# A change to a kernel

A Trainium2 kernel in raw Bass. Each change is traced through the code before it is run; then its result is given, and at the end why.

## The inputs

From the reference program:

~~~python
kernel_name = 'mk_decoder_postln_d1_seqx_r4_0fdf3f'
~~~

The reference program's inputs, by name, type and shape:

~~~text
x: float32 [8, 512, 256]
ctx_512: float32 [8, 1024, 128]
L0_attn_W_qkv: float32 [256, 3072]
L0_attn_RF: float32 [16, 64, 64]
L0_attn_W_out: float32 [1024, 256]
L0_attn_b_out: float32 [256]
L0_xattn_Wk: float32 [256, 256]
L0_xattn_bk: float32 [256]
L0_xattn_Wq: float32 [256, 256]
L0_xattn_bq: float32 [256]
L0_xattn_Wv: float32 [256, 256]
L0_xattn_bv: float32 [256]
L0_xattn_Wck: float32 [128, 256]
L0_xattn_bck: float32 [256]
L0_xattn_Wcq: float32 [256, 256]
L0_xattn_bcq: float32 [256]
L0_xattn_Wcv: float32 [128, 256]
L0_xattn_bcv: float32 [256]
L0_xattn_Wp: float32 [256, 256]
L0_xattn_bp: float32 [256]
L0_ffn_gate_w: float32 [8, 256]
L0_ffn_gate_b: float32 [8]
L0_ffn_w1: float32 [8, 1024, 256]
L0_ffn_b1: float32 [8, 1024]
L0_ffn_w2: float32 [8, 256, 1024]
L0_ffn_b2: float32 [8, 256]
~~~

## The kernel

This version passes the check below. Parts that the changes do not touch are left out, as marked.

~~~python
import numpy as np
import concourse.bass as bass
from concourse import mybir
from contextlib import ExitStack
F32 = mybir.dt.float32
F32R = mybir.dt.float32r
BF16 = mybir.dt.bfloat16
I32 = mybir.dt.int32
U32 = mybir.dt.uint32
ALU = mybir.AluOpType
ACT = mybir.ActivationFunctionType
AX = mybir.AxisListType
P = 128
B, T, C = 8, 512, 256
NT = T // P
KC = C // P
# ... lines 17 to 24 left out
E, HID = 8, 1024
NHC = HID // P
LN_EPS = 1e-5
STAB = 1e-6
SCALE = float(1.0 / np.sqrt(XD))
# ... lines 30 to 36 left out
JOBS = [("kf2", "D"), ("kf3", "D"), ("g0", "A"), ("ksum", "D"), ("norm", "D"),
# ... lines 38 to 43 left out
NQF = 4
NJ = len(JOBS)
JN = {name: n for n, (name, _) in enumerate(JOBS)}
ACT_AT = {name: sum(w in "AB" for _, w in JOBS[:n + 1]) for n, (name, w) in enumerate(JOBS)}
DVE_AT = {name: sum(w in "DB" for _, w in JOBS[:n + 1]) for n, (name, w) in enumerate(JOBS)}
N_ACT, N_DVE = ACT_AT["gate"], DVE_AT["gate"]
STAGED = {"kc0": (0, 0, ("qc1", "q1")), "kc1": (1, 0, ("q0", "k1")), "qc0": (0, 0, ("kc0",)), "q0": (1, 0, ("kc1",)),
          "k0": (0, T, ("kc0",)), "qc1": (0, 0, ("qc0",)), "q1": (0, T, ("k0",)), "k1": (1, T, ("kc1",))}
LAST_STAGED = ("q0", "qc1", "q1", "k1")
ST = {n: 16 * (2 if n[0] == "q" else 1) for n in STAGED}
HB = 2
PAIRS = XH // HB
SLOTS = 5
EARLY = 2
SLOT_LOADS = [sum(p % SLOTS == i for p in range(PAIRS)) for i in range(SLOTS)]
BANK = 512
MAX_SELF = [[(3, 0)], [(2, 0), (0, 384)], [(1, 0)]]
EXP_SELF = [[(0, 0)], [(1, 0), (3, 384)], [(2, 0)]]
NSELF = len(EXP_SELF)
NU = NSELF + NTC
E_COLS = [512, 512, 256] + [BANK] * NTC
NMU = 2 * NT + len(MAX_SELF)
MBANKS = 3
MAXES = NMU * HB
ERING = 4
AHEAD = 6
ROW_AFTER = 4
LAG = 2
def heads_order():
    maxima = []
    for p in range(PAIRS):
        maxima += [("max", p, m) for m in range(MAXES)]
    for p in range(PAIRS):
        at = maxima.index(("max", p, MAXES - 1)) + 1 + (ROW_AFTER if p + 1 < PAIRS else 0)
        maxima.insert(at, ("row", p, 0))
    first = maxima.index(("row", 0, 0)) + 1 + (AHEAD - ROW_AFTER)
    order, maxima = maxima[:first], maxima[first:]
    for p in range(PAIRS):
        for n in range(NU):
            order.append(("exp", p, n))
            if n == LAG + 1 and p:
                order.append(("turn", p - 1, 0))
            some = HB + (n == NU - 1)
            order += maxima[:some]
            maxima = maxima[some:]
            if n >= LAG or p:
                order.append(("weigh", *divmod(p * NU + n - LAG, NU)))
            if n == LAG - 1 and p:
                order.append(("keep", p - 1, 0))
    assert not maxima
    return order + [("weigh", PAIRS - 1, NU - LAG + n) for n in range(LAG)] + [("keep", PAIRS - 1, 0), ("turn", PAIRS - 1, 0)]
ORDER = heads_order()
RING = [e for e in ORDER if e[0] in ("max", "row", "turn")]
RING_AT = {e: n for n, e in enumerate(RING)}
# ... lines 98 to 104 stand in the diff
MAXT = B * T // TILE
# ... lines 106 to 112 stand in the diff
            tri_d, iota_d, number_d, out, nb=B):
    x2d = nc.dram_tensor("x2d", [B * T, C], F32, kind="Internal").ap()
    xs = nc.dram_tensor("xs", [NTILE, TILE, CR], F32, kind="Internal").ap()
    with nc.sbuf_tensor("onehot", [P, B * NT, E], F32) as onehot:
        attentions(nc, x, xT, ctxT, wqkT, wv_l, rf, w_out, b_out, wk, bk, wq, bq, wv, bv, wck, bck,
                   wcq, bcq, wcv, bcv, wp, bp, gate_wT, gate_b, ident_d, mask_qk, mask_kq, sel_d, fold_d,
                   onehot, x2d.rearrange("(b t) c -> b t c", b=B), xs, nb)
        experts(nc, onehot, x2d, xs, w1T, b1p, w2T, b2, ident_d, tri_d, iota_d, number_d, out)
def attentions(nc, x, xT, ctxT, wqkT, wv_l, rf, w_out, b_out, wk, bk, wq, bq, wv, bv, wck, bck,
               wcq, bcq, wcv, bcv, wp, bp, gate_wT, gate_b, ident_d, mask_qk, mask_kq, sel_d, fold_d,
               onehot, x2d, xs, nb):
    scr_k = {name: nc.dram_tensor(f"scr_{name}", [PAIRS, HB, XD, 2, w], F32, kind="Internal").ap()
             for name, w in (("k", T), ("kc", TC_))}
    scr_q = {name: nc.dram_tensor(f"scr_{name}", [PAIRS, HB, XD, 2, 2, T], F32, kind="Internal").ap()
             for name in ("q", "qc")}
    ctx = ExitStack()
    with ctx:
        def sb(name, shape, dt=F32):
            return ctx.enter_context(nc.sbuf_tensor(name, shape, dt))
        def sem(name):
            return ctx.enter_context(nc.semaphore(name))
        ident = sb("ident", [P, P])
        iden2 = sb("iden2", [P, 2, P], BF16)
        mqk2 = sb("mqk2", [P, 2, P], BF16)
        sel = sb("sel", [P, NPAIR, P], F32R)
        lowrow = sb("lowrow", [P, 1])
        rowno = sb("rowno", [P, 1], I32)
        rowin = sb("rowin", [P, 1], I32)
        onescol = sb("onescol", [P, 1])
        wqf = sb("wqf", [P, KC, LR])
        wkf = sb("wkf", [P, KC, LR])
        wvl = sb("wvl", [P, KC, LR])
        wo = sb("wo", [P, NPAIR, C])
        wq_s = sb("wq_s", [P, KC, C])
        wk_s = sb("wk_s", [P, KC, C])
        wcq_s = sb("wcq_s", [P, KC, C])
        wv_s = sb("wv_s", [P, KC, C])
        wp_s = sb("wp_s", [P, KC, C])
        wck_s = sb("wck_s", [P, C])
        wcv_s = sb("wcv_s", [P, C])
        gw_s = sb("gw_s", [P, KC, E])
        bias_c = sb("bias_c", [P, 4, KC])
        bo_bc = sb("bo_bc", [P, C])
        bp_bc = sb("bp_bc", [P, C])
        bv_bc = sb("bv_bc", [P, C])
        bcv_bc = sb("bcv_bc", [P, C])
        gb_bc = sb("gb_bc", [P, E])
        rank8 = sb("rank8", [P, E])
        x_s = sb("x_s", [P, NT, C])
        xT_s = sb("xT_s", [P, KC, T])
        ctxT_s = sb("ctxT_s", [P, TC_])
        with nc.sbuf_tensor("big_a", [P, NPAIR * T], F32) as big_a, \
                nc.sbuf_tensor("big_b", [P, NT * LR], F32) as big_b, \
                nc.sbuf_tensor("big_c", [P, NTC * XH * ZW], F32) as big_c:
# ... lines 167 to 175 left out
        g_s = big_c[:, 0:KC * LR].rearrange("p (k r) -> p k r", k=KC)
        m_s = big_c[:, KC * LR:KC * LR + NPAIR * C].rearrange("p (j c) -> p j c", j=NPAIR)
# ... lines 178 to 192 left out
        with nc.sbuf_tensor("x1T", [P, KC, T], F32) as x1T:
# ... lines 194 to 209 left out
        lg = sb("lg", [P, NT, E])
        lmax = sb("lmax", [P, NT])
        lw = sb("lw", [P, NT, E])
# ... lines 213 to 231 left out
        s_ln = sem("s_ln")
# ... lines 233 to 244 left out
        s_past = sem("s_past")
# ... lines 246 to 248 left out
        s_pace = sem("s_pace")
# ... lines 250 to 257 left out
        blank = x1[:].rearrange("p i c -> p (i c)")[:, 0:BLANKS * CR]
        NZ = NTILE * TILE // (P * BLANKS)
        assert NZ * P * BLANKS == NTILE * TILE
        @block.sync
        def _(sp):
# ... lines 263 to 292 left out
            for dst, src in ((bo_bc, b_out), (bp_bc, bp), (bv_bc, bv), (bcv_bc, bcv), (gb_bc, gate_b)):
                const(dst[:], src.rearrange("(a c) -> a c", a=1).broadcast_to([P, dst.shape[1]]))
# ... lines 295 to 301 left out
            for n in range(NZ):
                sp.dma_start(xs_flat[:, n * BLANKS * CR:(n + 1) * BLANKS * CR], blank).then_inc(s_blank, 16)
# ... lines 304 to 316 left out
            def stored(b, names):
                for n in names:
                    sp.wait_ge(s_st[n], cur(b, ST[n], ST[n]))
                    sp.sem_inc(s_pace, 1)
            def free_slot(b, p):
                if p >= SLOTS:
                    sp.wait_ge(s_sc, cur(b, NEXP, (p - SLOTS + 1) * NU))
                    sp.sem_inc(s_pace, 1)
                if p == SLOTS - 1:
                    sp.wait_ge(s_tile, cur(b, NJ, JN["v"] + 1))
                    sp.sem_inc(s_pace, 1)
            def load_keys(name, p, at, done):
                src = scr_k[name][p].rearrange("a r w t -> (a r w) t")
                rows, cols = src.shape
                sp.dma_start(hk[p % SLOTS][:, at:at + cols].bitcast(F32),
                             src.unsqueeze(1).broadcast_to([rows, 2, cols])).then_inc(done, 16)
# ... lines 333 to 342 left out
            with sp.Fori(0, nb) as b:
# ... lines 344 to 350 left out
                sp.sem_inc(s_pace, 1)
# ... lines 352 to 359 left out
                sp.sem_inc(s_pace, 1)
                following = sp.snap((b + 1) % nb)
                for p in range(EARLY, PAIRS):
# ... lines 363 to 369 left out
                    if p == PAIRS // 2 - 1:
                        sp.wait_ge(s_xb, cur(b, 2, 1))
                        sp.sem_inc(s_pace, 1)
                        sp.wait_ge(s_tile, cur(b, NJ, JN["v"] + 1))
                        sp.sem_inc(s_pace, 1)
                        load_x(following)
                sp.wait_ge(s_ln, cur(b, 2, 2))
                sp.sem_inc(s_pace, 1)
# ... lines 378 to 382 left out
        def _(pool):
# ... lines 384 to 386 left out
            nc.gpsimd.iota(rowno[:], [[0, 1]], base=0, channel_multiplier=1).then_inc(s_rows, 1)
# ... lines 388 to 390 left out
            with pool.Fori(0, nb) as b:
                pool.wait_ge(s_x, (b + 1) * 48)
                pool.wait_ge(s_dve, cur(b, N_DVE, DVE_AT["proj1"] - N_DVE))
                for i in range(NT):
                    last = nc.gpsimd.tensor_tensor(xb[:, i, :], x_s[:, i, :], bo_bc[:], ALU.add)
                last.then_inc(s_xb, 1)
                pool.wait_ge(s_dve, cur(b, N_DVE, DVE_AT["kf1"] - N_DVE))
                nc.gpsimd.tensor_tensor(psum01, phik[:, 0, :], phik[:, 1, :], ALU.add).then_inc(s_psum, 1)
                pool.wait_ge(s_dve, cur(b, N_DVE, DVE_AT["kf3"]))
                nc.gpsimd.tensor_tensor(psum23, phik[:, 2, :], phik[:, 3, :], ALU.add).then_inc(s_psum, 1)
                pool.wait_ge(s_psum, cur(b, 3, 2))
                nc.gpsimd.tensor_tensor(psum01, psum01, psum23, ALU.add).then_inc(s_psum, 1)
                pool.wait_ge(s_tile, cur(b, NJ, JN["attn1"] + 1))
                pool.sem_inc(s_past, 1)
                nc.gpsimd.memset(vca[:, :, :, XD:ZW], 1.0).then_inc(s_vone, 1)
                pool.wait_ge(s_ln, cur(b, 2, 1))
                for i in range(NT):
                    last = nc.gpsimd.tensor_tensor(xb[:, i, :], x1[:, i, :], bp_bc[:], ALU.add)
                last.then_inc(s_xb, 1)
                for p in range(PAIRS):
                    for n in range(NSELF):
                        k = p * NU + n
                        pool.wait_ge(s_exp, cur(b, NEXP, k + 1))
                        pool.sem_inc(s_past, 1)
# ... lines 415 to 420 left out
        def _(pe):
            mm, tr = nc.tensor.matmul, nc.tensor.transpose
# ... lines 423 to 428 left out
            for n in range(4):
                q, c = n // 2, n % 2
                for j in range(NPAIR):
                    last = mm(ps[n][:, j * P:(j + 1) * P], wqkT_s[:, q * NPAIR + j, c * P:(c + 1) * P],
                              rfbd[:, j, :], start=True, stop=True)
                last.then_inc(s_wprod, 1)
            def job(b, name, fill, act=None, dve=None):
# ... lines 436 to 438 left out
                former, who = JOBS[prev]
                a = [ACT_AT[former] - back * N_ACT] if who == "A" else []
                d = [DVE_AT[former] - back * N_DVE] if who != "A" else []
# ... lines 442 to 448 left out
            def ring_slot(b, entry):
                n = RING_AT[entry]
                if n >= MBANKS:
                    kind, p, _ = former = RING[n - MBANKS]
                    if kind == "row":
                        pe.wait_ge(s_mrow, cur(b, PAIRS, p + 1))
                    else:
                        pe.wait_ge(s_red, cur(b, NRED, RED_AT[former]))
                return mbank[n % MBANKS]
            def max_unit(b, p, m):
# ... lines 459 to 465 left out
                if n >= 2 * NT:
                    for t, col in MAX_SELF[n - 2 * NT]:
                        w = (t + 1) * P
                        mm(pb[:, col:col + w], hq[i][at, t * P:(t + 1) * P], hk[i][at, 0:w], start=True, stop=False)
                        for half in range(2):
                            last = mm(pb[:, col + w - P:col + w], iden2[at, half, :], mqk2[at, half, :],
                                      start=False, stop=half == 1)
                else:
                    t, half = divmod(n, 2)
                    last = mm(pb, hq[i][at, T + t * P:T + (t + 1) * P],
# ... lines 476 to 483 left out
            def exp_scores(b, p, n):
# ... lines 485 to 491 left out
                neg = [minus[at, w:w + 1].broadcast_to([HROW, P]) for at in rows]
                if n < NSELF:
                    for j, col in EXP_SELF[n]:
                        w = T - j * P
                        for a, at in enumerate(rows):
                            mm(pb[a][:, col:col + w], hk[i][at, j * P:(j + 1) * P], hq[i][at, j * P:T],
                               start=True, stop=False)
                        for a, at in enumerate(rows):
                            last = mm(pb[a][:, col:col + w], neg[a], mrow[p % 2][at, j * P:T], start=False, stop=True)
                else:
                    j = n - NSELF
                    for a, at in enumerate(rows):
                        mm(pb[a], hk[i][at, T + j * P:T + (j + 1) * P], hq[i][at, T:2 * T], start=True, stop=False)
                    for a, at in enumerate(rows):
                        last = mm(pb[a], neg[a], mrow[p % 2][at, :], start=False, stop=True)
                last.then_inc(s_sc, 1)
            def weigh(b, p, n):
# ... lines 509 to 518 left out
                for j, col in (EXP_SELF[n] if own else [(n - NSELF, 0)]):
                    first = j if own else 0
                    for f in range(2):
# ... lines 522 to 524 left out
                        for a in range(HB):
# ... lines 526 to 530 left out
                            last = mm(z[row:row + ZW, (2 - len(tiles)) * P:2 * P], (va if own else vca)[:, j, p * HB + a, :], weights,
# ... lines 532 to 541 left out
            def qfeat(i):
                def fill(t):
                    for a in range(2):
                        j = 2 * i + a
                        for c in range(KC):
                            last = mm(t[:, a * T:(a + 1) * T], wqf[:, c, j * P:(j + 1) * P],
                                      xT_s[:, c, :], start=c == 0, stop=c == KC - 1)
                    return last
                return fill
            def kfeat(i):
                def fill(t):
                    for half in range(2):
                        for c in range(KC):
                            last = mm(t[:, half * 512:(half + 1) * 512], xT_s[:, c, i * P:(i + 1) * P],
                                      wkf[:, c, half * 512:(half + 1) * 512], start=c == 0, stop=c == KC - 1)
# ... lines 557 to 573 left out
            with pe.Fori(0, nb) as b:
                for i in range(2, NT):
                    job(b, f"kf{i}", kfeat(i))
                def gprod(m):
                    def fill(t):
                        for half in range(2):
                            for i in range(NT):
                                last = mm(t[:, half * 512:(half + 1) * 512], x_s[:, i, m * P:(m + 1) * P],
# ... lines 582 to 585 left out
                def fsum(t):
                    for j in range(NPAIR):
                        last = mm(t[:, j:j + 1], psum01[:, j * P:(j + 1) * P], onescol[:], start=True, stop=True)
# ... lines 589 to 591 left out
                def normprod(t):
                    for j in range(NPAIR):
                        q = j % NQ * QUAD
                        last = mm(t[q:q + QUAD, 0:T], ksbd[:, j * QUAD:(j + 1) * QUAD], phiq[:, j, :],
# ... lines 596 to 600 left out
                def kvprod(t):
                    for j in range(NPAIR):
                        for c in range(KC):
                            last = mm(t[:, j * P:(j + 1) * P], wvl[:, c, j * P:(j + 1) * P],
                                      g_s[:, c, j * P:(j + 1) * P], start=c == 0, stop=c == KC - 1)
                    return last
                def kcprod(m):
                    def fill(t):
                        for half in range(2):
                            last = mm(t[:, half * 512:(half + 1) * 512], wck_s[:, m * P:(m + 1) * P],
# ... lines 611 to 615 left out
                def mprod(k):
                    def fill(t):
                        for a in range(4):
                            j = 4 * k + a
                            last = mm(t[:, a * C:(a + 1) * C], kvbd[:, j, :], wo[:, j, :], start=True, stop=True)
                        return last
                    return fill
                def spread(k):
                    def fill(t):
                        for a in range(2):
                            last = mm(t[:, a * T:(a + 1) * T], sel[:, 2 * k + a, :], rT[:], start=True, stop=True)
# ... lines 627 to 634 left out
                def attn(half):
                    def fill(t):
                        for a in range(2):
                            i = 2 * half + a
                            for j in range(NPAIR):
                                last = mm(t[:, a * C:(a + 1) * C], phiq[:, j, i * P:(i + 1) * P], m_s[:, j, :],
# ... lines 641 to 645 left out
                def vcprod(k):
                    def fill(t):
                        for a in range(4):
                            last = mm(t[:, a * C:(a + 1) * C], ctxT_s[:, (4 * k + a) * P:(4 * k + a + 1) * P],
# ... lines 650 to 655 left out
                def turn(src):
                    def fill(t):
                        for c in range(KC):
# ... lines 659 to 662 left out
                pe.wait_ge(s_ln, cur(b, 2, 1))
                job(b, "x1T", turn(x1))
                def proj(w, m):
                    def fill(t):
                        for c in range(KC):
                            last = mm(t[:, 0:T], w[:, c, m * P:(m + 1) * P], x1T[:, c, :],
                                      start=c == 0, stop=c == KC - 1)
                        return last
                    return fill
                def rows(src, w, tiles=range(NT)):
                    def fill(t):
                        for n, i in enumerate(tiles):
                            for c in range(KC):
                                last = mm(t[:, n * C:(n + 1) * C], src[:, c, i * P:(i + 1) * P], w[:, c, :],
                                          start=c == 0, stop=c == KC - 1)
# ... lines 678 to 704 left out
                pe.wait_ge(s_ln, cur(b, 2, 2))
                job(b, "x2T", turn(x1))
                job(b, "kf1", kfeat(1))
                def gate(t):
                    for i in range(NT):
                        for c in range(KC):
                            last = mm(t[:, i * E:(i + 1) * E], x1T[:, c, i * P:(i + 1) * P], gw_s[:, c, :],
                                      start=c == 0, stop=c == KC - 1)
# ... lines 713 to 715 left out
        def _(act):
# ... lines 717 to 720 left out
            def relu_q(i, t):
                nc.scalar.activation(phiq[:, 2 * i:2 * i + 2, :], t[:].rearrange("p (a t) -> p a t", a=2),
                                     ACT.Relu).then_inc(s_act, 1)
# ... lines 724 to 728 left out
            with act.Fori(0, nb) as b:
# ... lines 730 to 733 left out
                nc.scalar.activation(g_s[:, 0, :], t[:], ACT.Copy).then_inc(s_act, 1)
                def high_part(name, bias_n, m, w):
# ... lines 736 to 739 left out
                    nc.scalar.activation(stage[:, stg, 0, at:at + w], t[:, 0:w], ACT.Identity,
                                         bias=bias_c[:, bias_n, m:m + 1]).then_inc(s_act, 1)
# ... lines 742 to 745 left out
                nc.scalar.activation(kvbd[0:LD, :, 0:LD], tv[0:LD, :, 0:LD], ACT.Copy)
                nc.scalar.activation(kvbd[LD:P, :, LD:P], tv[LD:P, :, LD:P], ACT.Copy).then_inc(s_act, 1)
                for k in range(2):
                    t = full(f"m{k}")
                    nc.scalar.activation(m_s[:, 4 * k:4 * k + 4, :], t[:].rearrange("p (a c) -> p a c", a=4),
                                         ACT.Copy).then_inc(s_act, 1)
                high_part("kc1", 1, 1, TC_)
                t = full("x1T")
                nc.scalar.activation(x1T[:], t[:].rearrange("p (c t) -> p c t", c=KC), ACT.Copy).then_inc(s_act, 1)
# ... lines 755 to 758 left out
                def maxima_rows(p):
# ... lines 760 to 763 left out
                    nc.scalar.activation(mrow[p % 2][:], mbank[n % MBANKS], ACT.Copy).then_inc(s_mrow, 1)
# ... lines 765 to 771 left out
                def keep(p):
# ... lines 773 to 775 left out
                    nc.scalar.activation(zk[:].rearrange("p w t -> p (w t)"), zbank, ACT.Copy).then_inc(s_keep, 1)
# ... lines 777 to 784 left out
                nc.scalar.activation(yT_s, t[:].rearrange("p (c t) -> p c t", c=KC), ACT.Copy).then_inc(s_act, 1)
# ... lines 786 to 788 left out
                nc.scalar.activation(x1T[:], t[:].rearrange("p (c t) -> p c t", c=KC), ACT.Copy).then_inc(s_act, 1)
        @block.vector
        def _(dve):
# ... lines 792 to 795 left out
            dve.sem_inc(s_ln, 2)
# ... lines 797 to 808 left out
            for e in range(E):
                v.memset(rank8[:, e:e + 1], float(E - e))
            v.memset(zk[:], 0.0).then_inc(s_setup, 1)
            dve.wait_ge(s_setup, 1)
            for n in range(BLANKS):
                last = v.memset(blank[:, n * CR + C:(n + 1) * CR], NOBODY)
            last.then_inc(s_setup, 1)
            for n, w in enumerate((wqf, wkf)):
                for c in range(KC):
# ... lines 818 to 840 left out
            with dve.Fori(0, nb) as b:
                def step(ins):
                    steps[0] += 1
                    ins.then_inc(s_dstep, 1)
                    dve.wait_ge(s_dstep, b * NSTEP + steps[0])
# ... lines 846 to 859 left out
                step(v.tensor_scalar(den[:], t[:, 0:T], STAB, None, ALU.add))
                step(v.reciprocal(den[:], den[:]))
                step(v.tensor_copy(rhi[:], den[:]))
                v.scalar_tensor_tensor(rT[:], rhi[:].bitcast(F32), lowrow[:, 0:1], den[:], ALU.mult, ALU.add).then_inc(s_dve, 1)
                t = full("g1")
                v.tensor_copy(g_s[:, 1, :], t[:]).then_inc(s_dve, 1)
                def low_part(name, bias_n, m, w):
# ... lines 867 to 869 left out
                    for c in range(0, w, 512):
                        last = v.scalar_tensor_tensor(stage[:, stg, 1, at + c:at + c + 512], t[:, c:c + 512],
                                                      bias_c[:, bias_n, m:m + 1],
                                                      stage[:, stg, 0, at + c:at + c + 512].bitcast(F32), ALU.add, ALU.subtract)
# ... lines 874 to 879 left out
                def residual(name, half):
                    t = full(name)
                    i = slice(2 * half, 2 * half + 2)
                    v.tensor_tensor(r_s[:, i, :], t[:, 0:2 * C].rearrange("p (i c) -> p i c", i=2), xb[:, i, :],
                                    ALU.add).then_inc(s_dve, 1)
# ... lines 885 to 887 left out
                    step(last)
                def layer_norm():
                    layer_norm_steps(v, step, r_s, x1, stats, mv, nwt, nwi, s_ln)
# ... lines 891 to 896 left out
                for k in range(2):
                    t = full(f"vc{k}")
                    for a in range(4):
                        last = v.tensor_tensor(vca[:, 4 * k + a, :, 0:XD],
                                               t[:, a * C:(a + 1) * C].rearrange("p (h d) -> p h d", h=XH),
                                               bcv_bc[:].rearrange("p (h d) -> p h d", h=XH), ALU.add)
# ... lines 903 to 909 left out
                for i in range(NT):
                    last = v.tensor_tensor(va[:, i, :, 0:XD],
                                           t[:, i * C:(i + 1) * C].rearrange("p (h d) -> p h d", h=XH),
                                           bv_bc[:].rearrange("p (h d) -> p h d", h=XH), ALU.add)
# ... lines 914 to 934 left out
                def results(p):
# ... lines 936 to 938 left out
                    step(v.reciprocal(rec[:], tv[:, :, XD]))
                    v.tensor_tensor(yn[:], tv[:, :, 0:XD], rec[:].unsqueeze(2).broadcast_to([P, 2 * NT * HB, XD]),
# ... lines 941 to 943 left out
                    v.tensor_tensor(y_s[:, :, p * HB * XD:(p + 1) * HB * XD], rows[:, 0], rows[:, 1], ALU.add).then_inc(s_ys, 1)
# ... lines 945 to 959 left out
                step(v.tensor_tensor(lg[:], t[:, 0:NT * E].rearrange("p (i e) -> p i e", i=NT),
                                     gb_bc[:].unsqueeze(1).broadcast_to([P, NT, E]), ALU.add))
                step(v.reduce_max(lmax[:], lg[:], AX.X))
                step(v.tensor_tensor(lw[:], lg[:], lmax[:].unsqueeze(2).broadcast_to([P, NT, E]), ALU.is_ge))
                step(v.tensor_tensor(lw[:], lw[:], rank8[:].unsqueeze(1).broadcast_to([P, NT, E]), ALU.mult))
                step(v.reduce_max(lmax[:], lw[:], AX.X))
                v.tensor_tensor(onehot[:, bass.ds(b * NT, NT), :], lw[:],
                                lmax[:].unsqueeze(2).broadcast_to([P, NT, E]), ALU.is_equal).then_inc(s_dve, 1)
            assert steps[0] == NSTEP, steps[0]
def layer_norm_steps(v, step, src, dst, stats, mv, nwt, nwi, done, n=NT):
    even, odd = stats[:, :, 1:3], stats[:, :, 4:6]
    v.tensor_tensor(mv[:, 0:2, :].rearrange("p w i -> p i w"), even, odd, ALU.add)
    step(v.tensor_tensor(mv[:, 2, :], stats[:, :, 1], stats[:, :, 4], ALU.subtract))
    v.tensor_scalar(mv[:, 0, :], mv[:, 0, :], 0.5, None, ALU.mult)
    v.tensor_scalar(mv[:, 1, :], mv[:, 1, :], 1.0 / C, LN_EPS, ALU.mult, ALU.add)
    step(v.scalar_tensor_tensor(mv[:, 3, :], mv[:, 2, :], 0.25, mv[:, 2, :], ALU.mult, ALU.mult))
    ve = nwt[:, 0, :]
    step(v.tensor_tensor(ve, mv[:, 1, :], mv[:, 3, :], ALU.add))
    step(v.tensor_scalar(nwi[:, 0, :], ve.bitcast(I32), 1, None, ALU.logical_shift_right))
    step(v.tensor_scalar(nwi[:, 1, :], nwi[:, 0, :], -1.0, float(0x5F3759DF), ALU.mult, ALU.add))
    y0 = nwi[:, 1, :].bitcast(F32)
    for k in range(3):
        a, t2, y1 = nwt[:, 1, :], nwt[:, 2, :], nwt[:, 3 + k % 2, :]
        step(v.scalar_tensor_tensor(a, y0, -0.5, y0, ALU.mult, ALU.mult))
        step(v.tensor_tensor(t2, a, ve, ALU.mult))
        step(v.scalar_tensor_tensor(y1, t2, 1.5, y0, ALU.add, ALU.mult))
        y0 = y1
    for i in range(n):
        last = v.tensor_scalar(dst[:, i, :], src[:, i, :], mv[:, 0, i:i + 1], y0[:, i:i + 1],
                               ALU.subtract, ALU.mult)
    last.then_inc(done, 1)
def experts(nc, onehot, x2d, xs, w1T, b1p, w2T, b2, ident_d, tri_d, iota_d, number_d, out):
    ctx = ExitStack()
    with ctx:
        def sb(name, shape, dt=F32):
            return ctx.enter_context(nc.sbuf_tensor(name, shape, dt))
        def sem(name):
            return ctx.enter_context(nc.semaphore(name))
        J = B * NT
        ident = sb("e_ident", [P, P])
        tri = sb("tri", [P, P])
        ones = sb("ones", [P, P])
        iota = sb("iota", [P, J])
        number = sb("number", [P, J])
        x2s = sb("x2s", [P, J, CR])
        within = sb("within", [P, J, E])
        cnt = sb("cnt", [P, J, E])
        cum = [sb(f"cum{i}", [P, J, E]) for i in range(2)]
        big = sb("big", [P, E, MAXT])
        mt = sb("mt", [P, MAXT])
        tiles = sb("tiles", [P, E])
        st = [sb(f"st{i}", [P, E]) for i in range(2)]
        eidf = sb("eidf", [P, NTILE])
        eidc = sb("eidc", [P, NTILE, E])
        eid = sb("eid", [P, NTILE], I32)
# ... lines 1015 to 1023 stand in the diff
        xinT = [sb(f"xinT{i}", [P, KC, TILE]) for i in range(2)]
        hT = [sb(f"hT{i}", [P, NHC, TILE]) for i in range(2)]
        yr = sb("yr", [P, TH, C])
        yo = [sb(f"yo{i}", [P, TH, C]) for i in range(2)]
        stats = sb("e_stats", [P, TH, 6])
        mv = sb("e_mv", [P, 4, TH])
        nwt = sb("e_nwt", [P, 5, TH])
        nwi = sb("e_nwi", [P, 2, TH], I32)
# ... lines 1032 to 1038 stand in the diff
        s_x2 = sem("e_x2")
        s_one = sem("e_ones")
        s_cnt = sem("e_cnt")
        s_step = sem("e_step")
# ... lines 1043 to 1048 stand in the diff
        s_base = sem("e_base")
        s_h = sem("e_h")
        s_ha = sem("e_ha")
        s_y = sem("e_y")
        s_yr = sem("e_yr")
        s_ln = sem("e_ln")
# ... lines 1055 to 1062 stand in the diff
                sp.dma_start(dst[:], src).then_inc(s_c, 16)
# ... lines 1064 to 1078 stand in the diff
            load_rows(0, 0)
# ... lines 1080 to 1093 stand in the diff
        @block.gpsimd
        def _(pool):
            pool.wait_ge(s_x2, 16 * B)
            pool.wait_ge(s_route, 1)
            xs_rows = xs.rearrange("t r c -> (t r) c")
            for j in range(J):
                nc.gpsimd.indirect_dma_start(
                    xs_rows, bass.IndirectOffsetOnAxis(slot[:, j:j + 1], 0), x2s[:, j, :], None,
                    bounds_check=NTILE * TILE - 1).then_inc(s_xs, 16)
# ... lines 1103 to 1128 stand in the diff
        def _(pe):
            mm, tr = nc.tensor.matmul, nc.tensor.transpose
# ... lines 1131 to 1138 stand in the diff
                for k in range(KC):
                    for n in range(TH):
                        last = tr(px[:, k * TILE + n * P:k * TILE + (n + 1) * P], xin[i][:, n, k * P:(k + 1) * P], ident[:])
# ... lines 1142 to 1157 stand in the diff
                    pe.wait_ge(s_in[1 - i], tt * IN_DMA + (i + 1) * IN_DMA)
# ... lines 1159 to 1168 stand in the diff
                for i in range(2):
                    tile(tt, i)
            tile(NTILE // 2, 0, False)
        @block.scalar
# ... lines 1173 to 1188 stand in the diff
                    copy_turned(1 - i)
            with act.Fori(0, NTILE // 2) as tt:
                for i in range(2):
                    tile(tt, i)
            tile(NTILE // 2, 0, False)
        @block.vector
        def _(dve):
            v = nc.vector
            steps = [0]
            def step(ins):
                steps[0] += 1
                ins.then_inc(s_step, 1)
                dve.wait_ge(s_step, steps[0])
            v.memset(ones[:], 1.0).then_inc(s_one, 1)
            dve.wait_ge(s_c, 64)
# ... lines 1204 to 1211 stand in the diff
                v.tensor_copy(dst[:, 0:k, :], src[:, 0:k, :])
                step(v.tensor_tensor(dst[:, k:J, :], src[:, k:J, :], src[:, 0:J - k, :], ALU.add))
                src, k, n = dst, 2 * k, n + 1
            total, other = src, cum[n % 2]
            step(v.tensor_tensor(big[:], mt[:].unsqueeze(1).broadcast_to([P, E, MAXT]),
                                 total[:, J - 1, :].unsqueeze(2).broadcast_to([P, E, MAXT]), ALU.is_lt))
            step(v.reduce_sum(tiles[:], big[:], AX.X))
            step(v.memset(st[0][:, 0:1], 0.0))
            step(v.tensor_copy(st[0][:, 1:E], tiles[:, 0:E - 1]))
            src, k, n = st[0], 1, 1
            while k < E:
                dst = st[n % 2]
                v.tensor_copy(dst[:, 0:k], src[:, 0:k])
                step(v.tensor_tensor(dst[:, k:E], src[:, k:E], src[:, 0:E - k], ALU.add))
                src, k, n = dst, 2 * k, n + 1
            first, firstrow = src, st[n % 2]
            step(v.tensor_scalar(firstrow[:], first[:], float(TILE), None, ALU.mult))
            step(v.tensor_tensor(other[:], total[:], cnt[:], ALU.subtract))
            step(v.tensor_tensor(other[:], other[:], within[:], ALU.add))
            step(v.tensor_tensor(other[:], other[:], firstrow[:].unsqueeze(1).broadcast_to([P, J, E]), ALU.add))
# ... lines 1232 to 1238 stand in the diff
            dve.sem_inc(s_yr, 2)
            routed = steps[0]
            steps[0] = 0
            dve.wait_ge(s_route, 2)
            def tile(tt, i):
                def tile_step(ins):
                    steps[0] += 1
                    ins.then_inc(s_step, 1)
                    dve.wait_ge(s_step, tt * E_STEPS + (routed + steps[0]))
                dve.wait_ge(s_y, tt * 2 + (i + 2))
                dve.wait_ge(s_base, tt * 2 + (i + 2))
                v.tensor_tensor(yr[:], py[i][:, :, 0:C], base[i][:], ALU.add).then_inc(s_yr, 1)
                dve.wait_ge(s_yr, tt * 2 + (i + 3))
                for n in range(TH):
                    last = v.bn_stats(stats[:, n, :], yr[:, n, :])
                tile_step(last)
                dve.wait_ge(s_sent, tt * 2 + (i + 1))
                layer_norm_steps(v, tile_step, yr, yo[i], stats, mv, nwt, nwi, s_ln, TH)
                dve.wait_ge(s_ln, tt * 2 + (i + 1))
            with dve.Fori(0, NTILE // 2) as tt:
                for i in range(2):
                    tile(tt, i)
            assert steps[0] == E_STEPS, steps[0]
            steps[0] = 0
            tile(NTILE // 2, 0)
_ORDER = ("x xT ctxT wqkT wv_l rf w_out b_out wk bk wq bq wv bv wck bck wcq bcq wcv bcv wp bp "
          "gate_wT gate_b w1T b1p w2T b2 ident mask_qk mask_kq sel fold tri iota number").split()
def kernel(**inputs):
    from concourse import bacc as _bacc
    from concourse.bass_utils import run_bass_kernel_spmd as _run
    d = {k: np.asarray(v) for k, v in inputs.items()}
    c = np.ascontiguousarray
    w_qkv = d["L0_attn_W_qkv"]
    a = {
        "x": d["x"], "xT": c(d["x"].transpose(0, 2, 1)), "ctxT": c(d["ctx_512"].transpose(0, 2, 1)),
        "wqkT": c(w_qkv[:, :2 * LR].T), "wv_l": c(w_qkv[:, 2 * LR:]), "rf": d["L0_attn_RF"],
        "w_out": d["L0_attn_W_out"], "b_out": d["L0_attn_b_out"],
        "gate_wT": c(d["L0_ffn_gate_w"].T), "gate_b": d["L0_ffn_gate_b"],
        "w1T": c(d["L0_ffn_w1"].transpose(0, 2, 1)),
        "b1p": c(d["L0_ffn_b1"].reshape(E, NHC, P).transpose(0, 2, 1)),
        "w2T": c(d["L0_ffn_w2"].transpose(0, 2, 1)), "b2": d["L0_ffn_b2"],
    }
    for n in ("k", "q", "v", "ck", "cq", "cv", "p"):
        a["w" + n], a["b" + n] = d["L0_xattn_W" + n], d["L0_xattn_b" + n]
    at = np.arange(P)
    a["ident"] = np.eye(P, dtype=np.float32)
    a["mask_qk"] = np.where(at[None, :] <= at[:, None], 0, NEG).astype(np.float32)
    a["mask_kq"] = np.where(at[:, None] <= at[None, :], 0, NEG).astype(np.float32)
    a["sel"] = np.zeros((3 * LH, NPAIR, P), np.float32)
    for h in range(LH):
        a["sel"][[h, 2 * LH + h], h // 2, h % 2 * LD:(h % 2 + 1) * LD] = 1
    a["fold"] = np.zeros((P, P), np.float32)
    for q in range(HG):
        for d in range(VW):
            a["fold"][q * HP + d, q * RW + d % RW] = 1
    a["tri"] = (at[:, None] < at[None, :]).astype(np.float32)
    a["iota"] = np.ascontiguousarray(np.broadcast_to(np.arange(B * NT, dtype=np.float32), (P, B * NT)))
    a["number"] = a["iota"] * P + at[:, None].astype(np.float32)
    nc = _bacc.Bacc("TRN2", target_bir_lowering=False, num_devices=1)
    arrays, args = {}, []
    for name in _ORDER:
        arrays[f"in_{name}"] = c(a[name])
        args.append(nc.dram_tensor(f"in_{name}", a[name].shape, mybir.dt.from_np(a[name].dtype), kind="ExternalInput").ap())
    args.append(nc.dram_tensor("out_0", (B, T, C), F32, kind="ExternalOutput").ap())
    decoder(nc, *args)
    r = _run(nc, [arrays], core_ids=[0])
    return r.results[0]["out_0"]
~~~

## The check

Each version is built for the chip and then run in the instruction-level simulator with its race detector on. The run must end, and the outputs must be finite and agree with the reference within bounds. A version can fail by a data race, a semaphore race, a deadlock, NaN or inf, wrong values, a read of memory that it has not written, or a refusal by the build. The simulator fills memory that was never written with NaN and refuses most reads of bytes that still belong to an earlier tile. The race detector takes semaphore waits and drains, with what follows from them, as order. Queue order serves between TensorE's matmuls and transposes, except in the row-tile case below; on another engine it does not order a compute instruction's write after an earlier compute instruction's read, whatever the distance. It also counts as data races, when nothing orders them, two engines on one PSUM bank and 32-partition quadrant, reads included; two matmuls from different row tiles of one tiling mode into one bank and quadrant; and two Pool instructions in which different Q7 cores both read or both write the same 16 partitions, the cores being counted from each operand's start partition. A wait on an engine's compute instruction covers its earlier compute instructions. Most reads of SBUF or PSUM bytes last written under another tensor's name are refused, padding included.

## Change 1, to the kernel above

~~~diff
--- before.py
+++ after.py
@@ -98,7 +98,7 @@
 NRING, NRED = len(RING), sum(e[0] != "row" for e in RING)
 RED_AT = {e: sum(f[0] != "row" for f in RING[:n + 1]) for n, e in enumerate(RING)}
 NEXP = PAIRS * NU
-TILE = 256
+TILE = 128
 TH = TILE // P
 NTILE = (B * T + E * (TILE - 1)) // TILE
 assert NTILE % 2 == 1
@@ -106,7 +106,8 @@
 CR = C + 1
 E_STEPS = 30
 NOBODY = float(1 << 20)
-BLANKS = 2
+BLANKS = 3
+GROUP = 512 // TILE
 assert NTILE * TILE >= B * T + E * (TILE - 1) - (TILE - 1)
 def decoder(nc, x, xT, ctxT, wqkT, wv_l, rf, w_out, b_out, wk, bk, wq, bq, wv, bv, wck, bck, wcq, bcq,
             wcv, bcv, wp, bp, gate_wT, gate_b, w1T, b1p, w2T, b2, ident_d, mask_qk, mask_kq, sel_d, fold_d,
@@ -1015,9 +1016,10 @@
         slotf = sb("slotf", [P, J])
         slot = sb("slot", [P, J], U32)
         w1s = [sb(f"w1s{i}", [P, KC, HID]) for i in range(2)]
-        w2s = [sb(f"w2s{i}", [P, NHC, C]) for i in range(2)]
+        w2s = sb("w2s", [P, E * NHC * C])
         b1s = [sb(f"b1s{i}", [P, NHC]) for i in range(2)]
-        b2s = [sb(f"b2s{i}", [P, C]) for i in range(2)]
+        b2s = sb("b2s", [P, E * C])
+        upto = sb("upto", [P, NTILE])
         xin = [sb(f"xin{i}", [P, TH, CR]) for i in range(2)]
         home = [sb(f"home{i}", [P, TH], U32) for i in range(2)]
         base = [sb(f"base{i}", [P, TH, C]) for i in range(2)]
@@ -1032,7 +1034,6 @@
         px = ctx.enter_context(nc.psum_tensor("px", [P, 512], F32))
         ph = [ctx.enter_context(nc.psum_tensor(f"ph{i}", [P, 512], F32)) for i in range(2)]
         py = [ctx.enter_context(nc.psum_tensor(f"py{i}", [P, TH, 512], F32)) for i in range(2)]
-        pr = py[0]
         s_c = sem("e_const")
         s_pace = sem("e_pace")
         s_past = sem("e_past")
@@ -1043,6 +1044,7 @@
         s_route = sem("e_route")
         s_xs = sem("e_xs")
         s_w = [sem(f"e_w{i}") for i in range(2)]
+        s_w2 = sem("e_w2")
         s_in = [sem(f"e_in{i}") for i in range(2)]
         s_xt = sem("e_xt")
         s_xc = sem("e_xc")
@@ -1055,8 +1057,8 @@
         s_out = [sem(f"e_out{i}") for i in range(2)]
         s_sent = sem("e_sent")
         block = ctx.enter_context(nc.Block())
-        NH2 = NHC // 2
-        W_DMA, IN_DMA = 3 * 16, 2 * 16
+        NH2 = NHC // GROUP
+        W_DMA, IN_DMA, W2_DMA = 2 * 16, 16, (E + 1) * 16
         @block.sync
         def _(sp):
             for dst, src in ((ident, ident_d), (tri, tri_d), (iota, iota_d), (number, number_d)):
@@ -1064,15 +1066,16 @@
             for n in range(B):
                 sp.dma_start(x2s[:, n * NT:(n + 1) * NT, 0:C],
                              x2d[n * T:(n + 1) * T].rearrange("(n p) c -> p n c", p=P)).then_inc(s_x2, 16)
+            sp.dma_start(b2s[:], b2.rearrange("e c -> (e c)").unsqueeze(0).broadcast_to([P, E * C])).then_inc(s_w2, 16)
+            for e in range(E):
+                sp.dma_start(w2s[:, e * NHC * C:(e + 1) * NHC * C].rearrange("p (k c) -> p k c", k=NHC),
+                             w2T[e].rearrange("(k p) c -> p k c", p=P)).then_inc(s_w2, 16)
             sp.wait_ge(s_route, 2)
             def load_weights(t, i):
                 e = sp.value_load(eid[0:1, bass.ds(t, 1)], min_val=0, max_val=E - 1)
                 sp.dma_start(w1s[i][:], w1T[bass.ds(e, 1)].rearrange("a (k p) h -> p (a k) h", p=P)).then_inc(s_w[i], 16)
-                sp.dma_start(w2s[i][:], w2T[bass.ds(e, 1)].rearrange("a (k p) c -> p (a k) c", p=P)).then_inc(s_w[i], 16)
                 sp.dma_start(b1s[i][:], b1p[bass.ds(e, 1)].rearrange("a p k -> (a p) k")).then_inc(s_w[i], 16)
             def load_rows(t, i):
-                e = sp.value_load(eid[0:1, bass.ds(t, 1)], min_val=0, max_val=E - 1)
-                sp.dma_start(b2s[i][:], b2[bass.ds(e, 1)].broadcast_to([P, C])).then_inc(s_in[i], 16)
                 sp.dma_start(xin[i][:], xs[bass.ds(t, 1)].rearrange("a (n p) c -> p (a n) c", p=P)).then_inc(s_in[i], 16)
             load_weights(0, 0)
             sp.wait_ge(s_xs, 16 * J)
@@ -1080,14 +1083,14 @@
             with sp.Fori(0, NTILE // 2) as tt:
                 for i in range(2):
                     following = tt * 2 + (i + 1)
+                    sp.wait_ge(s_ha, tt * (2 * NH2) + (2 + i) * NH2)
+                    sp.sem_inc(s_pace, 1)
+                    load_weights(following, 1 - i)
                     sp.wait_ge(s_base, tt * 2 + (i + 1))
                     sp.sem_inc(s_pace, 1)
                     sp.wait_ge(s_xt, tt * 2 + (i + 1))
                     sp.sem_inc(s_pace, 1)
                     load_rows(following, 1 - i)
-                    sp.wait_ge(s_y, tt * 2 + (i + 1))
-                    sp.sem_inc(s_pace, 1)
-                    load_weights(following, 1 - i)
             for i in range(2):
                 sp.wait_ge(s_w[i], (NTILE // 2 + (i == 0)) * W_DMA)
                 sp.wait_ge(s_in[i], (NTILE // 2 + (i == 0)) * IN_DMA)
@@ -1103,26 +1106,30 @@
             pool.sem_inc(s_base, 1)
             pool.sem_inc(s_sent, 2)
             out_rows = out.rearrange("b t c -> (b t) c")
-            def tile(tt, i):
-                pool.wait_ge(s_in[i], (tt + 1) * IN_DMA)
-                pool.wait_ge(s_yr, tt * 2 + (i + 1))
+            pool.wait_ge(s_w2, W2_DMA)
+            pool.wait_ge(s_route, 2)
+            def tile(t, i, landed, former=None):
+                pool.wait_ge(s_in[i], landed)
+                e = pool.value_load(eid[0:1, bass.ds(t, 1)], min_val=0, max_val=E - 1)
+                pool.wait_ge(s_yr, t + 1)
                 nc.gpsimd.tensor_tensor(base[i][:], xin[i][:, :, 0:C],
-                                        b2s[i][:].unsqueeze(1).broadcast_to([P, TH, C]), ALU.add)
+                                        b2s[:, bass.ds(e * C, C)].unsqueeze(1).broadcast_to([P, TH, C]), ALU.add)
                 nc.gpsimd.tensor_copy(home[i][:], xin[i][:, :, C]).then_inc(s_base, 1)
-                pool.wait_ge(s_base, tt * 2 + (i + 2))
+                if former is not None:
+                    pool.wait_ge(s_out[1 - i], former)
+                    pool.sem_inc(s_sent, 1)
+                pool.wait_ge(s_base, t + 2)
                 pool.sem_inc(s_past, 1)
-                pool.wait_ge(s_ln, tt * 2 + (i + 1))
+                pool.wait_ge(s_ln, t + 1)
                 pool.sem_inc(s_past, 1)
                 for n in range(TH):
                     nc.gpsimd.indirect_dma_start(
                         out_rows, bass.IndirectOffsetOnAxis(home[i][:, n:n + 1], 0), yo[i][:, n, :], None,
                         bounds_check=B * T - 1, oob_is_err=False).then_inc(s_out[i], 16)
-                pool.wait_ge(s_out[i], (tt + 1) * (TH * 16))
-                pool.sem_inc(s_sent, 1)
+            tile(0, 0, IN_DMA)
             with pool.Fori(0, NTILE // 2) as tt:
-                for i in range(2):
-                    tile(tt, i)
-            tile(NTILE // 2, 0)
+                tile(tt * 2 + 1, 1, tt * IN_DMA + IN_DMA, tt * (TH * 16) + TH * 16)
+                tile(tt * 2 + 2, 0, tt * IN_DMA + 2 * IN_DMA, tt * (TH * 16) + TH * 16)
             for i in range(2):
                 pool.wait_ge(s_out[i], (NTILE // 2 + (i == 0)) * (TH * 16))
         @block.tensor
@@ -1131,8 +1138,8 @@
             oh = onehot[:].rearrange("p n e -> p (n e)")
             pe.wait_ge(s_c, 64)
             pe.wait_ge(s_one, 1)
-            mm(pr[:, 0, 0:J * E], tri[:], oh, start=True, stop=True)
-            mm(pr[:, 1, 0:J * E], ones[:], oh, start=True, stop=True).then_inc(s_cnt, 1)
+            mm(py[0][:, 0, 0:J * E], tri[:], oh, start=True, stop=True)
+            mm(py[1][:, 0, 0:J * E], ones[:], oh, start=True, stop=True).then_inc(s_cnt, 1)
             pe.sem_inc(s_h, 2 * NH2)
             pe.sem_inc(s_y, 1)
             def turn(i):
@@ -1142,16 +1149,19 @@
                 last.then_inc(s_xt, 1)
             pe.wait_ge(s_in[0], IN_DMA)
             turn(0)
+            pe.wait_ge(s_w2, W2_DMA)
+            pe.wait_ge(s_route, 2)
             def tile(tt, i, more=True):
+                e = pe.value_load(eid[0:1, bass.ds(tt * 2 + i, 1)], min_val=0, max_val=E - 1)
                 pe.wait_ge(s_w[i], (tt + 1) * W_DMA)
                 pe.wait_ge(s_xc, tt * 2 + (i + 1))
                 for c in range(NH2):
                     g = i * NH2 + c
                     pe.wait_ge(s_ha, tt * (2 * NH2) + (2 * NH2 + g - 1))
-                    for a in range(2):
+                    for a in range(GROUP):
                         for k in range(KC):
                             last = mm(ph[g % 2][:, a * TILE:(a + 1) * TILE],
-                                      w1s[i][:, k, (2 * c + a) * P:(2 * c + a + 1) * P], xinT[i][:, k, :],
+                                      w1s[i][:, k, (GROUP * c + a) * P:(GROUP * c + a + 1) * P], xinT[i][:, k, :],
                                       start=k == 0, stop=k == KC - 1)
                     last.then_inc(s_h, 1)
                 if more:
@@ -1159,10 +1169,10 @@
                     turn(1 - i)
                 pe.wait_ge(s_yr, tt * 2 + (i + 1))
                 for c in range(NHC):
-                    if c % 2 == 0:
-                        pe.wait_ge(s_ha, tt * (2 * NH2) + (2 * NH2 + i * NH2 + c // 2 + 1))
+                    if c % GROUP == 0:
+                        pe.wait_ge(s_ha, tt * (2 * NH2) + (2 * NH2 + i * NH2 + c // GROUP + 1))
                     for n in range(TH):
-                        last = mm(py[i][:, n, 0:C], hT[i][:, c, n * P:(n + 1) * P], w2s[i][:, c, :],
+                        last = mm(py[i][:, n, 0:C], hT[i][:, c, n * P:(n + 1) * P], w2s[:, bass.ds(e * (NHC * C) + c * C, C)],
                                   start=c == 0, stop=c == NHC - 1)
                 last.then_inc(s_y, 1)
             with pe.Fori(0, NTILE // 2) as tt:
@@ -1173,16 +1183,16 @@
         def _(act):
             act.sem_inc(s_ha, 2 * NH2)
             def copy_turned(i):
-                nc.scalar.activation(xinT[i][:], px[:].rearrange("p (k t) -> p k t", k=KC), ACT.Copy).then_inc(s_xc, 1)
+                nc.scalar.activation(xinT[i][:], px[:, 0:KC * TILE].rearrange("p (k t) -> p k t", k=KC), ACT.Copy).then_inc(s_xc, 1)
             act.wait_ge(s_xt, 1)
             copy_turned(0)
             def tile(tt, i, more=True):
                 for c in range(NH2):
                     g = i * NH2 + c
                     act.wait_ge(s_h, tt * (2 * NH2) + (2 * NH2 + g + 1))
-                    for a in range(2):
-                        last = nc.scalar.activation(hT[i][:, 2 * c + a, :], ph[g % 2][:, a * TILE:(a + 1) * TILE],
-                                                    ACT.Relu, bias=b1s[i][:, 2 * c + a:2 * c + a + 1])
+                    for a in range(GROUP):
+                        last = nc.scalar.activation(hT[i][:, GROUP * c + a, :], ph[g % 2][:, a * TILE:(a + 1) * TILE],
+                                                    ACT.Relu, bias=b1s[i][:, GROUP * c + a:GROUP * c + a + 1])
                     last.then_inc(s_ha, 1)
                 if more:
                     act.wait_ge(s_xt, tt * 2 + (i + 2))
@@ -1204,8 +1214,8 @@
             v.tensor_copy(x2s[:, :, C], number[:])
             step(v.tensor_scalar(mt[:], iota[:, 0:MAXT], float(TILE), None, ALU.mult))
             dve.wait_ge(s_cnt, 1)
-            v.tensor_copy(within[:], pr[:, 0, 0:J * E].rearrange("p (n e) -> p n e", n=J))
-            step(v.tensor_copy(cnt[:], pr[:, 1, 0:J * E].rearrange("p (n e) -> p n e", n=J)))
+            v.tensor_copy(within[:], py[0][:, 0, 0:J * E].rearrange("p (n e) -> p n e", n=J))
+            step(v.tensor_copy(cnt[:], py[1][:, 0, 0:J * E].rearrange("p (n e) -> p n e", n=J)))
             src, k, n = cnt, 1, 0
             while k < J:
                 dst = cum[n % 2]
@@ -1232,7 +1242,9 @@
             step(v.tensor_tensor(other[:], other[:], onehot[:], ALU.mult))
             step(v.reduce_sum(slotf[:], other[:], AX.X))
             v.tensor_copy(slot[:], slotf[:]).then_inc(s_route, 1)
-            step(v.tensor_tensor(eidc[:], iota[:, 0:NTILE].unsqueeze(2).broadcast_to([P, NTILE, E]),
+            v.tensor_copy(upto[:, 0:J], iota[:])
+            step(v.tensor_scalar(upto[:, J:NTILE], iota[:, 0:NTILE - J], float(J), None, ALU.add))
+            step(v.tensor_tensor(eidc[:], upto[:].unsqueeze(2).broadcast_to([P, NTILE, E]),
                                  first[:].unsqueeze(1).broadcast_to([P, NTILE, E]), ALU.is_ge))
             step(v.reduce_sum(eidf[:], eidc[:], AX.X))
             v.tensor_scalar(eid[:], eidf[:], 1.0, None, ALU.subtract).then_inc(s_route, 1)
~~~

### Trace

1. Hunks in order.
   - Constants: `TILE` 256→128, so `TH` is 1; `NTILE`, `MAXT`, `NZ` follow; `BLANKS` 2→3; new `GROUP = 512 // TILE` = 4.
   - Buffers: `w2s` and `b2s` become single tensors holding all experts; `upto` [P, NTILE] is new; `pr` goes; `s_w2` is new.
   - Counts: `NH2` = 8 // 4 = 2, `W_DMA` = 32, `IN_DMA` = 16, `W2_DMA` = 144.
   - SP: nine preload DMAs; the weight load moves ahead of the row load and waits on `s_ha` instead of `s_y`.
   - Pool: reads `eid`, slices `b2s` by register, and waits for a scatter one tile later.
   - PE: count matmuls go to `py[0]`, `py[1]`; `value_load`; grouped h matmuls; register offset into `w2s`.
   - ACT: `px[:, 0:KC * TILE]`, groups of four. DVE: count reads and `upto`.

2. Constants. `NTILE` = (4096 + 8·127) // 128 = 5112 // 128 = 39, odd, so that assert holds. The other needs 39·128 = 4992 ≥ 4096 + 1016 − 127 = 4985, which holds. `NZ` = 4992 / 384 = 13 and 13·384 = 4992. `blank` spans 3·257 = 771 of the 1024 columns of `x1`. The loop `for n in range(BLANKS)` sets all three id columns. The zeroing of the other columns is in left-out lines; those lines do not change and `blank` is itself the slice, so nothing visible contradicts them. `MAXT` = 32 = J, so `iota[:, 0:MAXT]` is in range, and 32 thresholds at multiples of 128 cover a total of 4096.

3. Could `iota` be too short for 39 tiles? It has 32 columns, and `upto` exists for that. `v.tensor_copy(upto[:, 0:J], iota[:])` writes 0..31, and `upto[:, J:NTILE]` takes `iota[:, 0:7]` + 32 = 32..38. All 39 columns are written under the new name. The second is inside `step`, whose wait covers the earlier copy on the same engine, so the `is_ge` reads finished bytes. `eid` is the count of `first <= t` minus 1, from 0 to 7. The added step is counted in `routed`, which is taken later.

4. Space. `w2s` is 8·8·256·4 = 65536 bytes per partition, `b2s` 8192, `w1s` 16384, `x2s` 32896, `hT` 8192. With the small tensors the total is near 150 KiB, far below the roughly 208 KiB the Trainium skill's SBUF page calls usable. PSUM: `px`, two `ph` and two `py` at one bank each make five banks.

5. Count matmuls. `py[0][:, 0, 0:256]` and `py[1][:, 0, 0:256]` are separate banks; `s_cnt` sits on the second matmul. DVE reads both after `dve.wait_ge(s_cnt, 1)`, and the second read is in `step`. Can PE tile 0 or 1 overwrite them before the read? `pe.wait_ge(s_yr, tt * 2 + (i + 1))` asks 1 and 2, and `dve.sem_inc(s_yr, 2)` follows the waited copies. That line closes both banks.

6. SP preload. `b2s` is one DMA and the experts are eight, each adding 16: 144 = `W2_DMA`. Since PE and Pool wait for the full sum, no partial count can let them pass; the DMA page's warning about several transfers on one semaphore concerns waits below the total. Each `w2s` block is 2048 columns, [P, 8, 256], matching its source.

7. SP weight load. For tile t = 2tt + i the wait is `tt * 4 + (2 + i) * 2` = 2t + 4. `s_ha` starts at 4 and gains 2 per tile, so the wait means tiles 0..t−1 have finished their relus.
   - t = 0 asks 4: `w1s[1]`, not yet used, loads for tile 1.
   - t = 1 asks 6: tile 0 is done with `w1s[0]` and `b1s[0]`, and tile 2 loads into them.
   - t = 37 asks 78: tile 36 is done, tile 38 loads into slot 0.
   The relus wait on `s_h` from the matmuls, so PE's reads of `w1s` are covered too; the increment rides the last activation reading `b1s`. Was the old `s_y` wait also protecting `w2s`? It was, but `w2s` is never rewritten now. Final counts, 20 and 19 loads times 32, agree with the closing SP waits.

8. Row load. `s_base` ≥ t + 1 with an initial 1 means Pool tile t−1 has read `xin[1 - i]`; `s_xt` ≥ t + 1 means turns through t are done, t−1 included. PE's `tt * IN_DMA + (i + 1) * IN_DMA` gives 16(tt+1) for odd and 16(tt+2) for even tiles, one DMA each now. No `xin` load starts while another is open in its slot.

9. Pool. `landed` for tile 2tt+1 is 16(tt+1) and for 2tt+2 is 16(tt+2), correct. `former` is 16(tt+1) in both: `s_out[0]` after tiles 0..2tt and `s_out[1]` after 1..2tt+1.
   - `home[i]` is rewritten at tile t+2. Is tile t's scatter finished? Tile t+1 waits `s_out[1 - i]` for exactly it, before Pool reaches t+2.
   - `yo[i]`: `s_sent` starts at 2 and gains one in tiles 1, 2, and so on. DVE tile 2 asks 3, which Pool tile 1 adds after tile 0's scatter; DVE tile 37 asks 38, given by Pool tile 36 after tile 35's scatter.
   - `base[i]`: `s_yr` ≥ t + 1 means DVE has added tile t−2.
   - Scatters to `out` still follow one another, as each tile waits for the former one before its own.
   `home` reads `xin[:, :, C]`, shape [P, 1], as needed. The `b2s` slice at `e * C` ends at 2048 at most.

10. Deadlock? PE tile t waits in the middle for `s_in` of t+1. That needs Pool base t−1, hence Pool past tile t−2, hence `s_ln` t−1 from DVE, hence PE's y of t−2, already issued. DVE tile t−2 needs `s_sent` t−1, added in Pool tile t−3. The SP wait ahead of the row load needs only the relus of tile t−1. No cycle is found. Pool's increment precedes its own `s_ln` wait, so DVE never waits on a Pool step that waits on the same DVE tile.

11. PE h groups. Group G = 2t + c waits `s_ha` ≥ 4 + G − 1, so groups through G−2 are relued and `ph[G % 2]` is free. Four 128-column groups fill one 512-column bank one after another; a later `start` clears bits, not data, as the PSUM page states, and no earlier group is still accumulating. Weight columns reach (4·1 + 3 + 1)·128 = 1024. ACT waits 4 + G + 1, matching `pe.sem_inc(s_h, 2 * NH2)`. `hT` reads at c = 0 and 4 wait for groups 2t and 2t+1.

12. PE expert operand. `eid` is read after `pe.wait_ge(s_route, 2)`, met only when both DVE increments have landed; `eid` is never rewritten. The end offset is 7·2048 + 7·256 + 256 = 16384, the width. The last tile reads `eid` at 38. A register-held SBUF offset in a moving operand, and `value_load` on PE and Pool, use the form SP already has; the Trainium skill does not say anything against it.

13. ACT reads `px[:, 0:256]`, exactly the two transposes' columns, so no unwritten PSUM. `s_xc` holds PE's next turn off `px`. In `layer_norm_steps` with n = 1 the steps number 14; with `bn_stats` 15, twice 30 = `E_STEPS`.

14. Nothing fails on the printed lines. The riskiest new access is the deferred reuse of `home` and `yo`, closed by `pool.wait_ge(s_out[1 - i], former)` ahead of `pool.sem_inc(s_sent, 1)`. Residual doubt lies in the builder's treatment of register offsets on PE and Pool. The forecast is a pass.

Verdict before the run: it passes the check (chance of passing: 83 in 100).

### Result

The version passed the check. It also gave the right result on a Trainium2 chip.

## Why change 1 passed

A near version failed with a data race:

~~~text
RaceCondition: Single-core race (core 0)
WRITE(b1s0) without proper synchronization with prior op READ(b1s0) which is Activation instruction #998, but this WRITE is only synchronized with Activation instructions through #997. The current op is SDMA packets on HWDGE queue of SP (qSPDynamicHW) engines 0,1,2,3,4,5,6,7,8,9,10,11,12,13,14,15 (#479 on engine 0).
Prior Instruction I-5791 : ACT Activation wait:S[e_h]>=R[Activation_tmp_5788] out=[dt.float32@hT0_set:[[1024, 128], [1, 128]]] in=[dt.float32@ph0_set:[[512, 128], [1, 128]], dt.float32@b1s0_set:[[8, 128], [1, 1]], 1, 0] func=ActivationFunctionType.Relu 
[cut]
~~~

From that version to this one (the hunks that bear on the fault; 4 others are left out):

~~~diff
--- before.py
+++ after.py
@@ -1083,5 +1084,5 @@
                 for i in range(2):
                     following = tt * 2 + (i + 1)
-                    sp.wait_ge(s_h, tt * (2 * NH2) + (2 + i) * NH2)
+                    sp.wait_ge(s_ha, tt * (2 * NH2) + (2 + i) * NH2)
                     sp.sem_inc(s_pace, 1)
                     load_weights(following, 1 - i)
~~~

The easiest break was the weight load, which the change moves ahead of the row load. Before the change `sp.wait_ge(s_y, tt * 2 + (i + 1))` protected it: the output matmuls behind `s_y` had themselves waited on `s_ha`, so every relu reading `b1s` had finished.

Here `sp.wait_ge(s_ha, tt * (2 * NH2) + (2 + i) * NH2)` does it. With `NH2` = 2 and `act.sem_inc(s_ha, 2 * NH2)`, tile t asks 2t + 4, met when tiles 0 to t−1 have finished both relu groups. The increment rides the last activation of a group, the reader of `b1s[1 - i]`. Each relu had waited on `s_h`, so PE's reads of `w1s[1 - i]` are covered too.

The near version waited on `s_h` with the same number. That counts the hidden matmuls, which end before the activations that read their result and the bias. It therefore covers `w1s` but not `b1s`, and the message names that pair: an SP DMA write of `b1s0` against Activation #998, an `ActivationFunctionType.Relu` with `b1s0` as input, with order only through #997. The deciding rule comes from the code and the message: when a DMA overwrites bytes that compute engines have read, the waits or drains ahead of it must cover each engine's last reader of those bytes, a wait by counting it or, as `s_y` did, later work from which its completion follows.

This version also ran correctly on a chip; the near version on a chip is not run.

The trace in hindsight. The forecast was right. Step 7 decided it: it gives 2t + 4, takes t = 0, 1 and 37 to 4, 6 and 78, and notes that the increment "rides the last activation reading `b1s`", the read that raced in the near version. Step 14 ranked the reuse of `home` and `yo` as riskier; step 9's counts for it hold on recount, including 38 for DVE tile 37.

Step 2 leaned on left-out lines for the zeroing of `blank`. The pass settles for the build the doubt of steps 12 and 14 about register offsets on PE and Pool, and the chip run shows them working in this kernel.

To carry over. When a buffer reload is moved earlier onto another semaphore, list every engine that reads each buffer in the load and check that the new wait covers the last read of each: here the weights end with PE's matmuls, the bias with ACT's relus.
